# A change to a kernel

A Trainium2 kernel in raw Bass. Each change is traced through the code before it is run; then its result is given, and at the end why.

## The inputs

The reference program's inputs, by name, type and shape:

~~~text
x: float32 [1, 1024, 128]
ctx_1024: float32 [1, 6404, 128]
L0_attn_W_dq: float32 [128, 32]
L0_attn_W_uq: float32 [32, 128]
L0_attn_W_dkv: float32 [128, 32]
L0_attn_W_uk: float32 [32, 128]
L0_attn_W_uv: float32 [32, 128]
L0_attn_W_o: float32 [128, 128]
L0_xattn_Wq: float32 [128, 16, 8]
L0_xattn_Wk: float32 [128, 16, 8]
L0_xattn_Wv: float32 [128, 16, 8]
L0_xattn_Wo: float32 [16, 8, 128]
L0_ffn_w_gate: float32 [384, 128]
L0_ffn_w_up: float32 [384, 128]
L0_ffn_w_down: float32 [128, 384]
~~~

## The kernel

This version passes the check below. Parts that the changes do not touch are left out, as marked.

~~~python
from contextlib import ExitStack
import numpy as np
import concourse.bass as bass
from concourse import mybir
S, SC, D, H, DK, DC, FF = 1024, 6404, 128, 16, 8, 32, 384
P = 128
NT = S // P
NP = H // 2
KT = SC // P + 1
TAIL = SC - (KT - 1) * P
CH = 4
NCH = KT // CH
# ... lines 13 to 20 left out
BLOCKS = 24
HALF = 512
# ... lines 23 to 25 left out
MAGIC = 1.5 * 2.0 ** 23
MASKED = -1.0e38
SAFE = 40.0
EPS = 1e-5
def build(nc, x, ctx, wdq, wuq, wdkv, wuk, wuv, wo_s, wq, wk, wv, wo_x, wg, wu, wd,
          ident_in, mask_in, heads_in, out, force_exact=False):
    f32, bf16, i32 = mybir.dt.float32, mybir.dt.bfloat16, mybir.dt.int32
    ALU, ACT, AX = mybir.AluOpType, mybir.ActivationFunctionType, mybir.AxisListType
    ABSMAX = bass.bass_isa.ReduceOp.absmax
    st = ExitStack()
    with st:
        def sb(name, shape, dt=f32):
            return st.enter_context(nc.sbuf_tensor(name, shape, dt))
        def sem(name):
            return st.enter_context(nc.semaphore(name))
        q_dram = nc.dram_tensor("q_parts", (2, 3, P, S), bf16, kind="Internal").ap()
        ks_dram = nc.dram_tensor("self_k_parts", (3, P, S), bf16, kind="Internal").ap()
        kx_dram = nc.dram_tensor("ctx_k_parts", (3, P, KT * P), bf16, kind="Internal").ap()
        ident = sb("ident", [P, P])
        identb = sb("identb", [P, P], bf16)
# ... lines 46 to 52 stand in the diff
        w_uk = sb("w_uk", [DC, D])
        w_uv = sb("w_uv", [DC, D])
# ... lines 55 to 59 left out
        wraw = sb("wraw", [P, 9, P])
# ... lines 61 to 63 left out
        X = sb("X", [P, NT, D])
        XN = sb("XN", [P, NT, D])
# ... lines 66 to 72 stand in the diff
        QQ = sb("QQ", [P, H, S], bf16)
        KS = sb("KS", [ROWS, NP, S], bf16)
        KX = sb("KX", [ROWS, 3, NP, P], bf16)
        VS = sb("VS", [P, NT, 4, 4, 32])
# ... lines 77 to 79 left out
        OT = sb("OT", [P, 2, S])
# ... lines 81 to 92 left out
        col = sb("col", [P, 24])
        flag = sb("flag", [1, 1], i32)
        ps = st.enter_context(nc.psum_tensor("ps", [P, 8, HALF], f32))
        prf = PR[:].rearrange("p u a n -> p u (a n)")
# ... lines 97 to 103 stand in the diff
        sc, winv = (w[:].rearrange("p (b o) -> p b o", o=1).to_broadcast([P, 36, BLK]) for w in (wscale, wmax))
        names = """consts x_loaded weights_loaded ffn_w_loaded ctx_tail_loaded identb_ready
            n_used ctx_t_ready ctxT_ready k_ready k_copied k_rem k_part2 k_sq k_parts k_tail_stored v_ready v_copied n_ready n_copied
            w_ready w_t_ready w_t_copied pool_step pool_init dve_step q_stored q_spread ks_stored ks_spread
            lat_ready lat_copied qk_ready qk_first qk_parts vs_ready vs_copied m_scores m_reduced neg_parts neg_t neg_copied
            neg_rows self_ready self_exp self_pv self_out q_cleared xq_ready xq_first xq_parts xsq x_norm xq_stored
            bound_col bound_all bound_root flag_ready slow_loaded slow_scores slow_reduced slow_neg slow_t slow_copied
            slow_rows xs_ready x_exp x_pv x_out v_staged am_col am_all up_ready up_copied gate_ready gate_copied gate_q sig_raw sig_done
            oq_ready y_ready y_done out_stored""".split()
        s = {n: sem(n) for n in names}
        ctx_loaded = [sem(f"ctx_loaded{b}") for b in range(2)]
# ... lines 115 to 121 stand in the diff
        def fill_keys(eng, dst, src, done):
            for lo, n in KRUNS:
                eng.dma_start(dst[lo * 16:(lo + n) * 16], src[0:n].rearrange("i (r p) n -> (i r) p n", r=16)).then_inc(done, 16)
        def fill_queries(eng, k, done, at):
            for i, part_no in enumerate(QPART):
                for slot in range(2):
                    r = i * 16 + slot * 8
                    eng.dma_start(QQ[r:r + 8, slot:H:2, at],
                                  q_dram[k, part_no].rearrange("(s d p) n -> s d p n", s=2, d=DK)[slot, :, :, at]).then_inc(done, 16)
        def fill_shift(eng, hh, done):
            for i in range(3):
                eng.dma_start(QQ[SHIFT + i:SHIFT + i + 1, NP * hh:NP * hh + NP, :].rearrange("o h (t q) -> o (h t) q", q=P),
                              nT[:, hh, i, :]).then_inc(done, 16)
        def self_units():
            return [(hh, qb, kt, 4 * hh + p) for hh in range(2) for qb in range(2) for kt in range(4 * qb + 4) for p in range(4)]
# ... lines 137 to 142 stand in the diff
        @block.sync
        def _(sp):
            def load_chunk(c, b):
                src = ctx[0, 0:NCH * CH * P, :].rearrange("(c t p) d -> c p t d", p=P, t=CH)[bass.ds(c, 1)]
                sp.dma_start(C[:, b, :, :], src.rearrange("c p t d -> p (c t) d")).then_inc(ctx_loaded[b], 16)
            sp.dma_start(X[:], x[0].rearrange("(t p) d -> p t d", p=P)).then_inc(s["x_loaded"], 16)
            sp.dma_start(ident[:], ident_in).then_inc(s["consts"], 16)
            for dst, src in ((w_dq, wdq), (w_dkv, wdkv), (w_uq, wuq), (w_uk, wuk), (w_uv, wuv)):
                sp.dma_start(dst[:], src).then_inc(s["weights_loaded"], 16)
            sp.dma_start(mask[:], mask_in).then_inc(s["weights_loaded"], 16)
            for k, w in enumerate((wg, wu)):
                sp.dma_start(wraw[:, 3 * k:3 * k + 3, :], w.rearrange("(t p) i -> p t i", p=P)).then_inc(s["ffn_w_loaded"], 16)
            sp.dma_start(wraw[:, 6:9, :], wd.rearrange("o (t i) -> o t i", i=P)).then_inc(s["ffn_w_loaded"], 16)
            for dst, src in ((w_k, wk), (w_v, wv.rearrange("d n h -> d (n h)")), (w_q, wq)):
                sp.dma_start(dst[:], src).then_inc(s["weights_loaded"], 16)
            sp.dma_start(headsum[:], heads_in).then_inc(s["weights_loaded"], 16)
            sp.dma_start(w_ox[:], wo_x.rearrange("n h d -> (n h) d")).then_inc(s["weights_loaded"], 16)
            sp.dma_start(w_os[:], wo_s).then_inc(s["weights_loaded"], 16)
# ... lines 161 to 174 stand in the diff
                    load_chunk(2 * i + b, b)
            sp.wait_ge(s["ctx_t_ready"], NCH - 1)
            lo = NCH * CH * P
# ... lines 178 to 184 left out
            sp.wait_ge(k_stored, 16 * NCH)
# ... lines 186 to 188 left out
            for h in range(2):
                at = slice(h * HALF, h * HALF + HALF)
                sp.wait_ge(s["xq_parts"], h + 1)
                sp.dma_start(q_dram[1].rearrange("i p n -> p i n")[:, :, at], part[:, :, at]).then_inc(s["xq_stored"], 16)
# ... lines 193 to 220 left out
            for half in range(2):
                sp.wait_ge(s["y_done"], half + 1)
                sp.dma_start(ov[:, 4 * half:4 * half + 4, :], XN[:, 4 * half:4 * half + 4, :]).then_inc(s["out_stored"], 16)
            sp.wait_ge(s["out_stored"], 32)
        @block.gpsimd
        def _(pool):
            steps = [0]
            def step(ins):
# ... lines 229 to 242 stand in the diff
            pool.wait_ge(s["pool_init"], 1)
            step(pool.memset(VS[:], 0.0))
# ... lines 245 to 251 left out
            def key_parts(c, b, n, stored, count):
                pool.wait_ge(s["k_copied"], c + (1 + GRANT))
                pool.tensor_tensor(crem[:, 0:n], kf[:, 0:n], cpart[:, b, 0, 0:n], ALU.subtract).then_inc(s["k_rem"], 1)
                pool.wait_ge(s["k_part2"], c + 1)
                pool.tensor_tensor(cpart[:, b, 2, 0:n], crem[:, 0:n], cpart[:, b, 1, 0:n], ALU.subtract).then_inc(s["k_parts"], 1)
                pool.wait_ge(s["k_parts"], c + 1)
                pool.dma_start(kv[:, :, bass.ds(c * (CH * P), n)], cpart[:, b, :, 0:n]).then_inc(stored, 16)
                pool.wait_ge(stored, count)
            with pool.Fori(0, NCH // 2) as i:
                for b in range(2):
                    key_parts(2 * i + b, b, CH * P, k_stored, i * 32 + (16 * b + 16))
            key_parts(NCH, 0, REST, s["k_tail_stored"], 16)
# ... lines 264 to 296 stand in the diff
                               ps[:, 6 + t // 4, (t % 4) * P:(t % 4) * P + P].rearrange("p (j c d) -> p c j d", j=4, d=DK),
                               ACT.Copy).then_inc(s["vs_copied"], 1)
            def chunk(c, b, n, values):
                act.wait_ge(s["ctx_t_ready"], c + 1)
                act.activation(CT[:, b, 0:n], ps[:, 4, 0:n], ACT.Copy).then_inc(s["ctxT_ready"], 1)
                act.wait_ge(s["k_ready"], c + 1)
                act.wait_ge(s["k_rem"], c + GRANT)
                act.activation(kf[:, 0:n], ps[:, 5, 0:n], ACT.Copy)
                act.activation(cpart[:, b, 0, 0:n], ps[:, 5, 0:n], ACT.Copy).then_inc(s["k_copied"], 1)
                act.activation(csq[:, 0:n], ps[:, 5, 0:n], ACT.Square).then_inc(s["k_sq"], 1)
                act.wait_ge(s["k_rem"], c + (1 + GRANT))
                act.activation(cpart[:, b, 1, 0:n], crem[:, 0:n], ACT.Copy).then_inc(s["k_part2"], 1)
                act.wait_ge(s["v_ready"], c + 1)
                values()
# ... lines 311 to 317 stand in the diff
                        act.activation(V9[:, bass.ds((2 * i + b) * CH, CH), :, 0:8],
                                       ps[:, 6, :].rearrange("p (t h d) -> p t h d", t=CH, d=DK), ACT.Copy).then_inc(s["v_copied"], 1)
                    chunk(2 * i + b, b, CH * P, values)
            def last_values():
                act.activation(V9[:, KT - 3:KT - 1, :, 0:8],
                               ps[:, 6, 0:2 * P].rearrange("p (t h d) -> p t h d", t=2, d=DK), ACT.Copy)
                act.activation(V9[0:TAIL, KT - 1, :, 0:8], ps[0:TAIL, 6, 2 * P:3 * P].rearrange("p (h d) -> p h d", d=DK),
                               ACT.Copy).then_inc(s["v_copied"], 1)
            chunk(NCH, 0, REST, last_values)
            for g in range(3):
                act.wait_ge(s["w_t_ready"], g + 1)
                act.activation(wT[:, 3 * g:3 * g + 3, :], ps[:, 4 + g, 0:3 * P].rearrange("p (t i) -> p t i", i=P),
                               ACT.Copy).then_inc(s["w_t_copied"], 1)
            act.wait_ge(s["k_parts"], NCH + 1)
            for u, (hh, qb, kt, p) in enumerate(self_units()):
                lo = first_query(qb, kt)
# ... lines 334 to 340 stand in the diff
                    act.wait_ge(fin[k]["attnT"], half + 1)
                    act.activation(XT[:, half * 512:half * 512 + 512], ps[:, 2 * half, :], ACT.Copy).then_inc(fin[k]["attnTc"], 1)
            finish(0)
            norm(1)
# ... lines 345 to 354 stand in the diff
                    if p % 2 == 0 and not start:
                        act.wait_ge(s["x_pv"], half_of(base) + (p // 2 - 3))
                    b = 2 * ((UNITS * r + p) % 3)
                    act.activation(PR[:, p, :, :], ps[:, b:b + 2, :], ACT.Exp).then_inc(s["x_exp"], 1)
            for qb in range(2):
# ... lines 360 to 363 left out
                with act.Fori(1, KT // 3) as i:
                    for r in range(3):
# ... lines 366 to 372 stand in the diff
                    b = 2 * ((t + first) % 4)
                    act.activation(dst[:, t, :], ps[:, b:b + 2, :].rearrange("p b n -> p (b n)"), ACT.Copy).then_inc(copied, 1)
            for t in range(3):
                act.wait_ge(s["gate_q"], t + 1)
                act.activation(FB[:, t, :], GA[:, t, :], ACT.Sigmoid, scale=col[:, 14:15]).then_inc(s["sig_raw"], 1)
                act.wait_ge(s["sig_raw"], t + 1)
                act.activation(FB[:, t, :], FB[:, t, :], ACT.Copy, scale=65536.0, bias=MAGIC).then_inc(s["sig_done"], 1)
        @block.vector
        def _(dve):
            steps = [0]
            def step(ins):
                steps[0] += 1
                ins.then_inc(s["dve_step"], 1)
                dve.wait_ge(s["dve_step"], steps[0])
            def norm_stats(k, h):
                for t in range(4 * h, 4 * h + 4):
                    last = dve.bn_stats(stats[:, t, :], X[:, t, :])
                step(last)
                for t in range(4 * h, 4 * h + 4):
                    last = dve.bn_aggr(moments[:, t, :], stats[:, t, :])
# ... lines 393 to 406 stand in the diff
            norm_stats(0, 0)
            norm_stats(0, 1)
            norm_rows(0)
            dve.wait_ge(s["consts"], 16)
            dve.tensor_copy(identb[:], ident[:]).then_inc(s["identb_ready"], 1)
            for half in range(2):
                dve.wait_ge(s["lat_ready"], 2 * half + 2)
# ... lines 414 to 423 stand in the diff
            step(dve.reciprocal(wmax[:], wscale[:]))
            step(dve.tensor_tensor(wb, wb, winv, ALU.mult))
            step(dve.tensor_scalar(wraw[:], wraw[:], MAGIC, -MAGIC, ALU.add, ALU.add))
            step(dve.tensor_scalar(wraw[:], wraw[:], -WMAX - 1.0, WMAX, ALU.max, ALU.min))
            dve.tensor_tensor(wb, wb, sc, ALU.mult).then_inc(s["w_ready"], 1)
            def fold_norms(c, rows=HALF):
                dve.wait_ge(s["n_copied"], c + GRANT)
                dve.tensor_tensor(ksmax[:, 0:rows], ksmax[:, 0:rows], ksn[:, 0:rows], ALU.max).then_inc(s["n_used"], 1)
            def maxima(i, chunks):
                for v, (slot, qt, high, n) in enumerate(max_blocks()):
                    dve.wait_ge(s["m_scores"], i * BLOCKS + (v + 1))
                    dst = (mhigh[:, bass.ds(i * 2 + slot, 1), qt - 4:qt - 3].rearrange("p o t -> p (o t)") if high
                           else mx[:, bass.ds(i * (2 * NT) + (slot * NT + qt), 1)])
                    dve.reduce_max(dst, ps[:, v % 4, 0:n], AX.X).then_inc(s["m_reduced"], 1)
                    if v % (BLOCKS // 2) == BLOCKS // 2 - 2 and slot < chunks:
                        fold_norms(i * 2 + slot)
            def negatives(hh):
                dve.wait_ge(s["m_reduced"], (hh + 1) * (BLOCKS * NP // 2) + 4)
                at = slice(64 * hh, 64 * hh + 64)
# ... lines 443 to 447 left out
                dve.tensor_tensor(npart[:, 2, at], nrem[:, at], npart[:, 1, at], ALU.subtract).then_inc(s["neg_parts"], 1)
# ... lines 449 to 459 left out
            dve.wait_ge(s["n_used"], NCH + 2)
            step(dve.reduce_max(col[:, 0:1], ksmax[:], AX.X))
            def finish(k):
# ... lines 463 to 473 left out
                for h in range(2):
                    dve.wait_ge(fin[k]["y"], h + 1)
                    rows = X[:, 4 * h:4 * h + 4, :].rearrange("p t d -> p (t d)")
                    dve.tensor_tensor(rows, rows, ps[:, 2 * h + 1, :], ALU.add).then_inc(fin[k]["res"], 1)
# ... lines 478 to 480 left out
            for n, (hh, qb, groups) in enumerate(((0, 0, 8), (0, 1, 24), (1, 0, 32), (1, 1, 48))):
                dve.wait_ge(s["self_pv"], groups)
                dve.tensor_copy(OT[:, hh, qb * HALF:qb * HALF + HALF], ps[:, 6 + qb, :]).then_inc(s["self_out"], 1)
            finish(0)
# ... lines 485 to 493 stand in the diff
            dve.wait_ge(s["bound_root"], 1)
            step(dve.tensor_scalar(col[:, 4:5], col[:, 3:4], -1.0 if force_exact else SAFE, None, ALU.is_gt))
            step(dve.tensor_copy(flag[:], col[0:1, 4:5]))
            step(dve.tensor_scalar(col[:, 5:6], col[:, 4:5], -1.0, 1.0, ALU.mult, ALU.add))
# ... lines 498 to 508 stand in the diff
                dve.memset(mx[:], -3.0e38).then_inc(s["slow_reduced"], 4)
                def fold(t, n):
                    with dve.Fori(0, NP) as i:
                        for sl in range(2):
# ... lines 513 to 515 left out
                            dve.tensor_reduce(mtmp[:], ps[:, 2 * sl:2 * sl + 2, :].rearrange("p b (t n) -> p (b t) n", n=P)[:, :, 0:n],
                                              AX.X, ALU.max).then_inc(s["slow_reduced"], 1)
# ... lines 518 to 524 left out
                dve.tensor_scalar(npart[:, 0, :], mx[:], -1.0, None, ALU.mult).then_inc(s["slow_neg"], 1)
                dve.wait_ge(s["slow_neg"], 1)
                dve.scalar_tensor_tensor(nrem[:], mx[:], -1.0, npart[:, 0, :], ALU.mult, ALU.subtract).then_inc(s["slow_neg"], 1)
# ... lines 528 to 530 left out
                dve.tensor_tensor(npart[:, 2, :], nrem[:], npart[:, 1, :], ALU.subtract).then_inc(s["slow_neg"], 1)
                dve.wait_ge(s["slow_t"], 1)
                dve.tensor_copy(nT[:], ps[0:64, 0:2, :].bitcast(bf16)[:, :, 0:3 * P].rearrange("p h (i q) -> p h i q", i=3)).then_inc(s["slow_copied"], 1)
            def stage(step_no, src, r):
                if step_no is not None:
                    dve.wait_ge(s["x_pv"], step_no * 4 - 8)
                dve.tensor_copy(VX[:, r, :, :, 0:9], src.rearrange("p (j c) d -> p c j d", j=4)).then_inc(s["v_staged"], 1)
            for qb in range(2):
# ... lines 539 to 543 left out
                dve.wait_ge(s["x_pv"], (qb + 1) * KT * UNITS // 2)
                dve.tensor_copy(OT[:, :, qb * HALF:qb * HALF + HALF], ps[:, 6:8, :]).then_inc(s["x_out"], 1)
# ... lines 546 to 552 stand in the diff
                nred[0] += 1
                dve.wait_ge(s["am_all"], nred[0])
                if unit is None:
                    step(dve.tensor_scalar(col[:, to:to + 1], col[:, 9:10], 1.0 / QMAX, 1e-12, ALU.mult, ALU.max))
                    step(dve.reciprocal(col[:, factor:factor + 1], col[:, to:to + 1]))
# ... lines 558 to 562 left out
            def rounded(t, src, factor=11):
                return dve.tensor_scalar(t, src, col[:, factor:factor + 1], MAGIC, ALU.mult, ALU.add)
            def clipped(t):
                return dve.tensor_scalar(t, t, MAGIC + QMAX, -MAGIC, ALU.min, ALU.add)
            dve.wait_ge(ln[2]["norm"], 2)
            dve.tensor_reduce(col[:, 8:9], XN[:], AX.XY, ALU.max, apply_absolute_value=True).then_inc(s["am_col"], 1)
            scale_of(10, 11)
            for h in range(2):
                dve.wait_ge(ln[2]["T"], h + 1)
                step(rounded(XT[:, halves[h]], ps[:, h, :]))
# ... lines 573 to 615 stand in the diff
                dve.scalar_tensor_tensor(XN[:, xs, :], ps[:, 4 + half, :].rearrange("p (t d) -> p t d", t=4), col[:, 16:17],
                                         X[:, xs, :], ALU.mult, ALU.add).then_inc(s["y_done"], 1)
        @block.tensor
        def _(pe):
            mm = pe.matmul
            def norm_t(k):
                for t in range(NT):
                    if t % 4 == 0:
                        pe.wait_ge(ln[k]["norm"], t // 4 + 1)
                    last = pe.transpose(ps[:, t // 4, (t % 4) * P:(t % 4) * P + P], XN[:, t, :], ident[:])
                    if t % 4 == 3:
                        last.then_inc(ln[k]["T"], 1)
# ... lines 628 to 630 left out
            for half in range(2):
                pe.wait_ge(ln[0]["copied"], half + 1)
                xt = XT[:, half * 512:half * 512 + 512]
                mm(ps[0:DC, 4 + half, :], w_dkv[:], xt, start=True, stop=True).then_inc(s["lat_ready"], 1)
# ... lines 635 to 644 stand in the diff
                if t % 4 == 3:
                    last.then_inc(s["vs_ready"], 1)
            def chunk_step(k, c, b, n, tiles):
                if k in (0, 1):
                    if k == 0:
                        pe.wait_ge(s["ctxT_ready"], c + GRANT)
# ... lines 651 to 655 left out
                elif k == 2:
                    pe.wait_ge(s["ctxT_ready"], c + (1 + GRANT))
                    pe.wait_ge(s["k_sq"], c + GRANT)
                    mm(ps[:, 5, 0:n], w_k[:], CT[:, b, 0:n], start=True, stop=True).then_inc(s["k_ready"], 1)
                elif k < 7:
                    if k == 3:
                        pe.wait_ge(s["v_copied"], c + GRANT)
# ... lines 663 to 667 left out
                else:
                    pe.wait_ge(s["k_sq"], c + (1 + GRANT))
                    pe.wait_ge(s["n_copied"], c + GRANT)
                    mm(ps[:, 7, 0:n], headsum[:], csq[:, 0:n], start=True, stop=True).then_inc(s["n_ready"], 1)
            def max_block(i, v):
                slot, qt, high, n = max_blocks()[v]
                pe.wait_ge(s["m_reduced"], i * BLOCKS + (v + 1))
                if isinstance(i, int):
                    lhs, rhs = QQ[0:SELF_ROWS, 2 * i + slot, qt * P:qt * P + P], KS[0:SELF_ROWS, i, :]
                else:
                    lhs = QQ[0:SELF_ROWS, bass.ds(i * 2 + slot, 1), qt * P:qt * P + P].rearrange("r o q -> r (o q)")
                    rhs = KS[0:SELF_ROWS, bass.ds(i, 1), :].rearrange("r o k -> r (o k)")
                diag = high or qt < 4
                last = mm(ps[:, v % 4, 0:n], lhs, rhs[:, HALF * high:HALF * high + n], start=True, stop=not diag)
                if diag:
                    last = mm(ps[:, v % 4, n - P:n], identb[:], mask[:, 1, :], start=False, stop=True)
                last.then_inc(s["m_scores"], 1)
            def negs(banks, done):
# ... lines 686 to 688 left out
                last.then_inc(done, 1)
            pe.wait_ge(s["q_spread"], 192)
            pe.wait_ge(s["ks_spread"], KLOAD)
            pe.wait_ge(s["vs_copied"], NT)
# ... lines 693 to 709 left out
            with pe.Fori(NP // 2, NCH // 2) as i:
                pair(i)
            pe.wait_ge(s["ctx_tail_loaded"], 32)
            for v in range(BLOCKS):
# ... lines 714 to 740 stand in the diff
                        last = mm(bank[:, lo:lo + P], identb[:], mask[:, 0, :], start=False, stop=True)
                last.then_inc(s["self_ready"], 1)
# ... lines 743 to 746 left out
            def four_heads(v, pair, lo, start=False, stop=False, at=None, bank=None):
                at = pair if at is None else at
                place = pair // 2
                odd = place % 2
                bank = 6 + place // 2 if bank is None else bank
                for h in range(2 * pair, 2 * pair + 4):
                    c = h % 4
                    last = mm(ps[32 * c:32 * c + 32, bank, lo:HALF], window(v, h), PR[:, at + h // 2 - pair, h % 2, lo:HALF],
                              start=start and not odd, stop=bool(stop and odd))
                return last
# ... lines 757 to 767 stand in the diff
                    hh, qb, kt, p = units[2 * (g - LAG)]
                    if hh == 1 and (kt, p) == (0, 4):
                        pe.wait_ge(s["self_out"], qb + 1)
                    if (hh, qb, kt, p) == (0, 1, 0, 0):
# ... lines 772 to 777 stand in the diff
                    for a in range(2):
                        for t in range(4):
                            last = pe.transpose(ps[:, 2 * h + a, t * P:t * P + P], OT[:, a, (4 * h + t) * P:(4 * h + t) * P + P], ident[:])
# ... lines 781 to 793 left out
            for half in range(2):
                pe.wait_ge(ln[1]["copied"], half + 1)
                mm(ps[:, 4 + half, :], w_q[:], XT[:, half * 512:half * 512 + 512], start=True, stop=True).then_inc(s["xq_ready"], 1)
            for half in range(2):
                pe.wait_ge(s["xsq"], half + 1)
# ... lines 799 to 873 left out
            pe.wait_ge(ln[2]["copied"], 2)
# ... lines 875 to 895 left out
def kernel(**inputs):
# ... lines 897 to 900 left out
    at = np.arange(P)
# ... lines 902 to 906 left out
    for name in _INS:
# ... lines 908 to 912 left out
        args.append(nc.dram_tensor(f"in_{name}", a.shape, mybir.dt.from_np(a.dtype), kind="ExternalInput").ap())
    for name, a in (("ident", np.eye(P, dtype=np.float32)), ("masks", masks.astype(ml_dtypes.bfloat16)),
                    ("heads", heads.astype(ml_dtypes.bfloat16))):
        arrays[f"const_{name}"] = a
        args.append(nc.dram_tensor(f"const_{name}", a.shape, mybir.dt.from_np(a.dtype), kind="ExternalInput").ap())
    args.append(nc.dram_tensor("out", (1, S, D), mybir.dt.float32, kind="ExternalOutput").ap())
# ... lines 919 to 921 left out
~~~

## The check

Each version is built for the chip and then run in the instruction-level simulator with its race detector on. The run must end, and the outputs must be finite and agree with the reference within bounds. A version can fail by a data race, a semaphore race, a deadlock, NaN or inf, wrong values, a read of memory that it has not written, or a refusal by the build. The simulator fills memory that was never written with NaN and refuses most reads of bytes that still belong to an earlier tile.

## Change 1, to the kernel above

~~~diff
--- before.py
+++ after.py
@@ -46,7 +46,6 @@
         mask = sb("mask", [P, 2, P], bf16)
         headsum = sb("headsum", [P, P], bf16)
         zeros = sb("zeros", [P, P], bf16)
-        eps = sb("eps", [P, 1])
         w_dq = sb("w_dq", [D, DC])
         w_uq = sb("w_uq", [DC, D])
         w_dkv = sb("w_dkv", [D, DC])
@@ -66,7 +65,6 @@
         XT = sb("XT", [D, S])
         stats = sb("stats", [P, NT, 6])
         moments = sb("moments", [P, NT, 2])
-        std = sb("std", [P, NT])
         rstd = sb("rstd", [P, NT])
         part = sb("part", [P, 3, S], bf16)
         kpart = sb("kpart", [P, 3, S], bf16)
@@ -97,7 +95,7 @@
         lat = prf[0:DC, 0:2, :]
         crem, kf = prf[:, 2, 0:HALF], prf[:, 3, 0:HALF]
         csq = prf[:, 2, HALF:S].bitcast(bf16)[:, 0:HALF]
-        rem, qf = OT[:, 0, :], OT[:, 1, :]
+        rem = OT[:, 0, :]
         UP, GA = prf[:, 0:3, :], prf[:, 3:6, :]
         FB = QQ[:, 0:6, :].bitcast(f32).rearrange("p (t a) s -> p t (a s)", t=3)
         wb = wraw[:].rearrange("p t (b i) -> p (t b) i", i=BLK)
@@ -115,7 +113,7 @@
         kx_loaded = [sem(f"kx_loaded{b}") for b in range(3)]
         k_stored = sem("k_stored")
         xq_spread = [sem(f"xq_spread{h}") for h in range(2)]
-        ln = [{n: sem(f"ln{k}_{n}") for n in ("var", "std", "norm", "T", "copied")} for k in range(3)]
+        ln = [{n: sem(f"ln{k}_{n}") for n in ("var", "rstd", "norm", "T", "copied")} for k in range(3)]
         fin = [{n: sem(f"fin{k}_{n}") for n in ("back", "attn", "attnT", "attnTc", "y", "res")} for k in range(2)]
         granted = ("ctxT_ready", "k_sq", "k_copied", "k_rem", "v_copied", "n_copied")
         GRANT = 1
@@ -137,6 +135,9 @@
         def max_blocks():
             return [(slot, qt, high, min(HALF, (qt + 1) * P - HALF * high))
                     for slot in range(2) for qt in (4, 0, 5, 1, 6, 2, 7, 3) for high in range(1 + qt // 4)]
+        EARLY = BLOCKS // 6 * 2
+        def self_bank(u):
+            return 4 if u < EARLY else 2 * (u % 3)
         def first_query(qb, kt):
             return max(0, kt * P - qb * HALF)
         block = st.enter_context(nc.Block())
@@ -161,14 +162,14 @@
             for b in range(2):
                 load_chunk(b, b)
             sp.wait_ge(s["qk_parts"], 1)
+            sp.dma_start(q_dram[0].rearrange("i p n -> p i n"), part[:]).then_inc(s["q_stored"], 16)
+            sp.wait_ge(s["qk_parts"], 2)
             sp.dma_start(ks_dram.rearrange("i p n -> p i n"), kpart[:]).then_inc(s["ks_stored"], 16)
-            sp.wait_ge(s["qk_parts"], 2)
-            sp.dma_start(q_dram[0].rearrange("i p n -> p i n"), part[:]).then_inc(s["q_stored"], 16)
             sp.wait_ge(s["pool_init"], 1)
+            sp.wait_ge(s["q_stored"], 16)
+            fill_queries(sp, 0, s["q_spread"], slice(0, S))
             sp.wait_ge(s["ks_stored"], 16)
             fill_keys(sp, KS[:], ks_dram, s["ks_spread"])
-            sp.wait_ge(s["q_stored"], 16)
-            fill_queries(sp, 0, s["q_spread"], slice(0, S))
             with sp.Fori(1, NCH // 2) as i:
                 for b in range(2):
                     sp.wait_ge(s["ctx_t_ready"], 2 * i + (b - 1))
@@ -229,14 +230,21 @@
                 steps[0] += 1
                 ins.then_inc(s["pool_step"], 1)
                 pool.wait_ge(s["pool_step"], steps[0])
-            step(pool.memset(eps[:], EPS))
             step(pool.memset(ksn[:], 0.0))
             step(pool.memset(ksmax[:], 0.0))
+            def norm(k):
+                for h in range(2):
+                    at = slice(4 * h, 4 * h + 4)
+                    pool.wait_ge(ln[k]["var"], h + 1)
+                    pool.tensor_scalar(rstd[:, at], moments[:, at, 1:2].rearrange("p t o -> p (t o)"), EPS, -0.5,
+                                       ALU.add, ALU.pow).then_inc(ln[k]["rstd"], 1)
+                    pool.wait_ge(ln[k]["rstd"], h + 1)
             for n in granted:
                 pool.memset(zeros[:], 0.0).then_inc(s[n], GRANT)
                 pool.wait_ge(s[n], GRANT)
             pool.memset(zeros[:], 0.0).then_inc(s["m_reduced"], 4)
             pool.wait_ge(s["m_reduced"], 4)
+            norm(0)
             step(pool.memset(QQ[SHIFT:ROWS, :, :].bitcast(f32), TWO_ONES))
             step(pool.memset(QQ[0:SELF_ROWS, :, :].bitcast(i32), 0))
             pool.memset(KS[SHIFT:SELF_ROWS].bitcast(f32), TWO_ONES).then_inc(s["pool_init"], 1)
@@ -264,33 +272,31 @@
             pool.wait_ge(s["self_ready"], len(self_units()))
             pool.memset(QQ[SHIFT:ROWS - 1, :, :].bitcast(i32), 0).then_inc(s["q_cleared"], 1)
             pool.wait_ge(s["q_cleared"], 1)
+            norm(1)
             pool.wait_ge(s["bound_col"], 1)
             pool.partition_all_reduce(col[:, 2:3], col[:, 1:2], P, ABSMAX).then_inc(s["bound_all"], 1)
+            pool.wait_ge(s["bound_all"], 1)
+            pool.tensor_scalar(col[:, 3:4], col[:, 2:3], 0.5, None, ALU.pow).then_inc(s["bound_root"], 1)
+            pool.wait_ge(s["bound_root"], 1)
+            norm(2)
             for k in range(5):
                 pool.wait_ge(s["am_col"], k + 1)
                 pool.partition_all_reduce(col[:, 9:10], col[:, 8:9], P, ABSMAX).then_inc(s["am_all"], 1)
         @block.scalar
         def _(act):
-            def norm(k, copies=True):
-                for h in range(2):
-                    act.wait_ge(ln[k]["var"], h + 1)
-                    at = slice(4 * h, 4 * h + 4)
-                    act.activation(std[:, at], moments[:, at, 1:2].rearrange("p t o -> p (t o)"), ACT.Sqrt, bias=eps[:]).then_inc(ln[k]["std"], 1)
-                if copies:
-                    for half in range(2):
-                        act.wait_ge(ln[k]["T"], half + 1)
-                        act.activation(XT[:, half * 512:half * 512 + 512], ps[:, half, :], ACT.Copy).then_inc(ln[k]["copied"], 1)
-            act.wait_ge(s["pool_step"], 1)
+            def norm(k):
+                for half in range(2):
+                    act.wait_ge(ln[k]["T"], half + 1)
+                    act.activation(XT[:, half * 512:half * 512 + 512], ps[:, half, :], ACT.Copy).then_inc(ln[k]["copied"], 1)
             norm(0)
             for half in range(2):
                 act.wait_ge(s["lat_ready"], 2 * half + 1)
                 act.activation(lat[:, 1, half * 512:half * 512 + 512], ps[0:DC, 4 + half, :], ACT.Copy).then_inc(s["lat_copied"], 1)
             act.wait_ge(s["qk_ready"], 1)
+            act.activation(part[:, 0, :], ps[:, 0:2, :].rearrange("p b n -> p (b n)"), ACT.Copy, scale=DK ** -0.5).then_inc(s["qk_first"], 1)
+            act.wait_ge(s["qk_ready"], 2)
             act.activation(kpart[:, 0, :], ps[:, 2:4, :].rearrange("p b n -> p (b n)"), ACT.Copy).then_inc(s["qk_first"], 1)
-            act.wait_ge(s["qk_ready"], 2)
-            act.activation(qf, ps[:, 0:2, :].rearrange("p b n -> p (b n)"), ACT.Copy, scale=DK ** -0.5)
-            act.activation(part[:, 0, :], ps[:, 0:2, :].rearrange("p b n -> p (b n)"), ACT.Copy, scale=DK ** -0.5).then_inc(s["qk_first"], 1)
-            act.wait_ge(s["pool_step"], 7)
+            act.wait_ge(s["pool_step"], 6)
             for t in range(NT):
                 act.wait_ge(s["vs_ready"], t // 4 + 1)
                 act.activation(VS[:, t, :, :, 0:8],
@@ -311,7 +317,7 @@
                 act.wait_ge(s["n_ready"], c + 1)
                 act.wait_ge(s["n_used"], c + 1)
                 act.activation(ksn[:, 0:n], ps[:, 7, 0:n], ACT.Copy).then_inc(s["n_copied"], 1)
-            act.wait_ge(s["pool_step"], 10)
+            act.wait_ge(s["pool_step"], 9)
             with act.Fori(0, NCH // 2) as i:
                 for b in range(2):
                     def values():
@@ -334,7 +340,7 @@
                 act.wait_ge(s["self_ready"], u + 1)
                 if u % 2 == 0 and u >= 8:
                     act.wait_ge(s["self_pv"], u // 2 - 3)
-                b = 2 * (u % 3)
+                b = self_bank(u)
                 act.activation(PR[:, u % 8, :, lo:HALF], ps[:, b:b + 2, lo:HALF], ACT.Exp).then_inc(s["self_exp"], 1)
             def finish(k):
                 for half in range(2):
@@ -345,10 +351,7 @@
             for h in range(2):
                 at = slice(h * HALF, h * HALF + HALF)
                 act.wait_ge(s["xq_ready"], h + 1)
-                act.activation(part[:, 0, at], ps[:, 4 + h, :], ACT.Copy, scale=DK ** -0.5)
-                act.activation(qf[:, at], ps[:, 4 + h, :], ACT.Copy, scale=DK ** -0.5).then_inc(s["xq_first"], 1)
-            act.wait_ge(s["bound_all"], 1)
-            act.activation(col[:, 3:4], col[:, 2:3], ACT.Sqrt).then_inc(s["bound_root"], 1)
+                act.activation(part[:, 0, at], ps[:, 4 + h, :], ACT.Copy, scale=DK ** -0.5).then_inc(s["xq_first"], 1)
             def exp_tile(base, r, start=False):
                 for p in range(UNITS):
                     act.wait_ge(s["xs_ready"], base + (p + 1))
@@ -366,7 +369,6 @@
                         half_of = lambda v: i * (3 * UNITS // 2) + (qb * KT + r) * UNITS // 2
                         exp_tile(i * (3 * UNITS) + (qb * KT + r) * UNITS, r)
             finish(1)
-            norm(2, copies=False)
             for ready, dst, first, copied in ((s["up_ready"], UP, 0, s["up_copied"]), (s["gate_ready"], GA, 3, s["gate_copied"])):
                 for t in range(3):
                     act.wait_ge(ready, t + 1)
@@ -393,14 +395,20 @@
                 last.then_inc(ln[k]["var"], 1)
             def norm_rows(k):
                 for h in range(2):
-                    dve.wait_ge(ln[k]["std"], h + 1)
-                    step(dve.reciprocal(rstd[:, 4 * h:4 * h + 4], std[:, 4 * h:4 * h + 4]))
+                    dve.wait_ge(ln[k]["rstd"], h + 1)
                     for t in range(4 * h, 4 * h + 4):
                         last = dve.tensor_scalar(XN[:, t, :], X[:, t, :], moments[:, t, 0:1], rstd[:, t:t + 1],
                                                  ALU.subtract, ALU.mult)
                     last.then_inc(ln[k]["norm"], 1)
-            def other_parts(dst, src, done, at=slice(0, S)):
-                step(dve.tensor_tensor(rem[:, at], src, dst[:, 0, at], ALU.subtract))
+            def mark(ins):
+                steps[0] += 1
+                ins.then_inc(s["dve_step"], 1)
+                return steps[0]
+            def after(count):
+                dve.wait_ge(s["dve_step"], count)
+            def rest(src, scale, dst, at=slice(0, S)):
+                step(dve.scalar_tensor_tensor(rem[:, at], src, scale, dst[:, 0, at], ALU.mult, ALU.subtract))
+            def other_parts(dst, done, at=slice(0, S)):
                 step(dve.tensor_copy(dst[:, 1, at], rem[:, at]))
                 dve.tensor_tensor(dst[:, 2, at], rem[:, at], dst[:, 1, at], ALU.subtract).then_inc(done, 1)
             dve.wait_ge(s["x_loaded"], 16)
@@ -414,10 +422,12 @@
                 last = dve.tensor_copy(lat[:, 0, half * 512:half * 512 + 512], ps[0:DC, 2 + half, :])
             last.then_inc(s["lat_copied"], 1)
             dve.wait_ge(s["qk_first"], 1)
-            other_parts(kpart[:], ps[:, 2:4, :].rearrange("p b n -> p (b n)"), s["qk_parts"])
+            rest(ps[:, 0:2, :].rearrange("p b n -> p (b n)"), DK ** -0.5, part[:])
+            other_parts(part[:], s["qk_parts"])
             dve.wait_ge(s["qk_parts"], 1)
             dve.wait_ge(s["qk_first"], 2)
-            other_parts(part[:], qf, s["qk_parts"])
+            rest(ps[:, 2:4, :].rearrange("p b n -> p (b n)"), 1.0, kpart[:])
+            other_parts(kpart[:], s["qk_parts"])
             dve.wait_ge(s["ffn_w_loaded"], 48)
             step(dve.tensor_reduce(wmax[:], wb, AX.X, ALU.max, apply_absolute_value=True))
             step(dve.tensor_scalar(wscale[:], wmax[:], 1.0 / WMAX, 1e-12, ALU.mult, ALU.max))
@@ -485,9 +495,11 @@
             halves = [slice(h * HALF, h * HALF + HALF) for h in range(2)]
             dve.wait_ge(s["xq_first"], 1)
             dve.tensor_tensor(kpart[:, 0, halves[0]], part[:, 0, halves[0]], part[:, 0, halves[0]], ALU.mult).then_inc(s["xsq"], 1)
-            other_parts(part[:], qf[:, halves[0]], s["xq_parts"], halves[0])
+            rest(ps[:, 4, :], DK ** -0.5, part[:], halves[0])
+            other_parts(part[:], s["xq_parts"], halves[0])
             dve.wait_ge(s["xq_first"], 2)
             dve.tensor_tensor(kpart[:, 0, halves[1]], part[:, 0, halves[1]], part[:, 0, halves[1]], ALU.mult).then_inc(s["xsq"], 1)
+            rest(ps[:, 5, :], DK ** -0.5, part[:], halves[1])
             dve.wait_ge(s["x_norm"], 1)
             step(dve.reduce_max(col[:, 4:5], ps[:, 6:8, :].rearrange("p b n -> p (b n)"), AX.X))
             dve.tensor_scalar(col[:, 1:2], col[:, 4:5], col[:, 0:1], 1.03, ALU.mult, ALU.mult).then_inc(s["bound_col"], 1)
@@ -498,11 +510,11 @@
             step(dve.scalar_tensor_tensor(col[:, 6:7], col[:, 3:4], -1.0, col[:, 5:6], ALU.mult, ALU.mult))
             step(dve.tensor_scalar(col[:, 6:7], col[:, 6:7], -1.0, None, ALU.add))
             step(dve.tensor_scalar(col[:, 7:8], ident[:, ROWS - 1:ROWS], col[:, 6:7], 1.0, ALU.mult, ALU.add))
-            dve.wait_ge(s["pool_step"], 12)
+            dve.wait_ge(s["pool_step"], 11)
             rows = KX[SHIFT:ROWS].rearrange("r b p n -> r (b p n)")
             dve.tensor_scalar(rows, rows, col[SHIFT:ROWS, 7:8], None, ALU.mult).then_inc(s["flag_ready"], 1)
             dve.wait_ge(s["xq_parts"], 1)
-            other_parts(part[:], qf[:, halves[1]], s["xq_parts"], halves[1])
+            other_parts(part[:], s["xq_parts"], halves[1])
             dve.wait_ge(s["flag_ready"], 1)
             exact = dve.value_load(flag[0:1, 0:1], min_val=0, max_val=1)
             with dve.If(exact > 0):
@@ -546,7 +558,7 @@
             finish(1)
             nred = [0]
             def absmax(src, n):
-                step(dve.tensor_reduce(col[:, 20 + n:21 + n], src, AX.X, ALU.max, apply_absolute_value=True))
+                return dve.tensor_reduce(col[:, 20 + n:21 + n], src, AX.X, ALU.max, apply_absolute_value=True)
             def to_all():
                 dve.reduce_max(col[:, 8:9], col[:, 20:23], AX.X).then_inc(s["am_col"], 1)
             def scale_of(to, factor, unit=None):
@@ -573,43 +585,59 @@
                 clipped(XT[:, halves[h]]).then_inc(ln[2]["copied"], 1)
             for t in range(3):
                 dve.wait_ge(s["up_copied"], t + 1)
-                absmax(UP[:, t, :], t)
+                step(absmax(UP[:, t, :], t))
             to_all()
             scale_of(12, 19, unit=col[:, 10:11])
             for t in range(3):
                 dve.wait_ge(s["gate_copied"], t + 1)
-                absmax(GA[:, t, :], t)
+                step(absmax(GA[:, t, :], t))
                 if t < 2:
                     step(rounded(UP[:, t, :], UP[:, t, :], 19))
             to_all()
             step(clipped(UP[:, 0, :]))
             step(clipped(UP[:, 1, :]))
             scale_of(14, 11, unit=col[:, 10:11])
+            marks = [mark(rounded(GA[:, t, :], GA[:, t, :])) for t in range(3)]
             for t in range(3):
-                step(rounded(GA[:, t, :], GA[:, t, :]))
+                after(marks[t])
                 clipped(GA[:, t, :]).then_inc(s["gate_q"], 1)
             dve.wait_ge(s["gate_q"], 3)
             step(dve.tensor_scalar(col[:, 17:18], col[:, 14:15], 1.0 / 65536.0, None, ALU.mult))
-            for t in range(3):
-                dve.wait_ge(s["sig_done"], t + 1)
-                step(dve.tensor_scalar(FB[:, t, :], FB[:, t, :], MAGIC + 65535.0, -MAGIC, ALU.min, ALU.add))
-                step(dve.scalar_tensor_tensor(GA[:, t, :], GA[:, t, :], col[:, 17:18], FB[:, t, :], ALU.mult, ALU.mult))
-                absmax(GA[:, t, :], t)
+            for t in range(4):
+                if t < 3:
+                    dve.wait_ge(s["sig_done"], t + 1)
+                    clip = mark(dve.tensor_scalar(FB[:, t, :], FB[:, t, :], MAGIC + 65535.0, -MAGIC, ALU.min, ALU.add))
+                if t:
+                    after(product)
+                    largest = mark(absmax(GA[:, t - 1, :], t - 1))
+                if t < 3:
+                    after(clip)
+                    product = mark(dve.scalar_tensor_tensor(GA[:, t, :], GA[:, t, :], col[:, 17:18], FB[:, t, :], ALU.mult, ALU.mult))
+            after(largest)
             to_all()
             step(rounded(UP[:, 2, :], UP[:, 2, :], 19))
             step(clipped(UP[:, 2, :]))
             scale_of(15, 11)
+            marks = [mark(rounded(GA[:, t, :], GA[:, t, :])) for t in range(3)]
             for t in range(3):
-                step(rounded(GA[:, t, :], GA[:, t, :]))
-                step(clipped(GA[:, t, :]))
-                step(dve.tensor_tensor(GA[:, t, :], GA[:, t, :], UP[:, t, :], ALU.mult))
-                absmax(GA[:, t, :], t)
+                after(marks[t])
+                marks[t] = mark(clipped(GA[:, t, :]))
+            for t in range(3):
+                after(marks[t])
+                marks[t] = mark(dve.tensor_tensor(GA[:, t, :], GA[:, t, :], UP[:, t, :], ALU.mult))
+            for t in range(3):
+                after(marks[t])
+                marks[t] = mark(absmax(GA[:, t, :], t))
+            after(marks[2])
             to_all()
             step(dve.tensor_scalar(col[:, 18:19], col[:, 15:16], col[:, 12:13], None, ALU.mult))
             scale_of(16, 11, unit=col[:, 18:19])
+            marks = [mark(rounded(GA[:, :, at], GA[:, :, at])) for at in halves[:1]]
             for h in range(2):
-                step(rounded(GA[:, :, halves[h]], GA[:, :, halves[h]]))
+                after(marks[h])
                 clipped(GA[:, :, halves[h]]).then_inc(s["oq_ready"], 1)
+                if h == 0:
+                    marks.append(mark(rounded(GA[:, :, halves[1]], GA[:, :, halves[1]])))
             for half in range(2):
                 dve.wait_ge(s["y_ready"], half + 1)
                 xs = slice(4 * half, 4 * half + 4)
@@ -635,10 +663,10 @@
                 mm(ps[0:DC, 2 + half, :], w_dq[:], xt, start=True, stop=True).then_inc(s["lat_ready"], 1)
             pe.wait_ge(s["lat_copied"], 3)
             for half in range(2):
-                last = mm(ps[:, 2 + half, :], w_uk[:], lat[:, 1, half * 512:half * 512 + 512], start=True, stop=True)
+                last = mm(ps[:, half, :], w_uq[:], lat[:, 0, half * 512:half * 512 + 512], start=True, stop=True)
             last.then_inc(s["qk_ready"], 1)
             for half in range(2):
-                last = mm(ps[:, half, :], w_uq[:], lat[:, 0, half * 512:half * 512 + 512], start=True, stop=True)
+                last = mm(ps[:, 2 + half, :], w_uk[:], lat[:, 1, half * 512:half * 512 + 512], start=True, stop=True)
             last.then_inc(s["qk_ready"], 1)
             for t in range(NT):
                 last = mm(ps[:, 6 + t // 4, (t % 4) * P:(t % 4) * P + P], lat[:, 1, t * P:t * P + P], w_uv[:], start=True, stop=True)
@@ -714,27 +742,23 @@
                 max_block(NCH // 2, v)
                 if v in AT:
                     chunk_step(AT.index(v), NCH, 0, REST, [(0, P), (1, P), (2, TAIL)])
-            pe.wait_ge(s["w_ready"], 1)
-            pe.wait_ge(s["v_copied"], NCH + 1 + GRANT)
-            for v in range(BLOCKS):
-                max_block(NCH // 2 + 1, v)
-                if v < 9:
-                    last = pe.transpose(ps[:, 4 + v // 3, (v % 3) * P:(v % 3) * P + P], wraw[:, v, :], ident[:])
-                    if v % 3 == 2:
+                if v == BLOCKS // 2:
+                    pe.wait_ge(s["w_ready"], 1)
+                    pe.wait_ge(s["v_copied"], NCH + 1 + GRANT)
+                if BLOCKS // 2 <= v < BLOCKS // 2 + 9:
+                    w = v - BLOCKS // 2
+                    last = pe.transpose(ps[:, 4 + w // 3, (w % 3) * P:(w % 3) * P + P], wraw[:, w, :], ident[:])
+                    if w % 3 == 2:
                         last.then_inc(s["w_t_ready"], 1)
-            pe.wait_ge(s["w_t_copied"], 3)
-            pe.wait_ge(s["n_copied"], NCH + 1 + GRANT)
-            pe.wait_ge(s["m_reduced"], BLOCKS * NP + 4)
-            pe.wait_ge(s["neg_rows"], 48)
             def self_scores(u, hh, qb, kt, p):
-                if u >= 3:
-                    pe.wait_ge(s["self_exp"], u - 2)
+                if u:
+                    pe.wait_ge(s["self_exp"], u if u <= EARLY else max(EARLY, u - 2))
                 if (hh, qb, kt, p) == (1, 0, 0, 4):
                     pe.wait_ge(s["neg_rows"], 96)
                 lo = first_query(qb, kt)
                 diag = kt >= 4 * qb
                 for a in range(2):
-                    bank = ps[:, 2 * (u % 3) + a, :]
+                    bank = ps[:, self_bank(u) + a, :]
                     last = mm(bank[:, lo:HALF], KS[0:SELF_ROWS, p, kt * P:kt * P + P], QQ[0:SELF_ROWS, 2 * p + a, qb * HALF + lo:qb * HALF + HALF],
                               start=True, stop=not diag)
                     if diag:
@@ -757,11 +781,11 @@
             units = self_units()
             LAG = 2
             groups = len(units) // 2
-            for g in range(groups + LAG):
+            def self_group(g):
                 if g < groups:
                     for u in (2 * g, 2 * g + 1):
                         self_scores(u, *units[u])
-                if g == LAG:
+                if g == EARLY // 2 + 1:
                     pe.wait_ge(s["neg_parts"], 2)
                     negs([(1, 7)], s["neg_t"])
                 if g >= LAG:
@@ -772,6 +796,17 @@
                         pe.wait_ge(s["neg_copied"], 2)
                     pe.wait_ge(s["self_exp"], 2 * (g - LAG) + 2)
                     four_heads(VS[:, kt], p, first_query(qb, kt), kt == 0, kt == 4 * qb + 3, at=2 * (g - LAG) % 8, bank=6 + qb).then_inc(s["self_pv"], 1)
+            for v in range(BLOCKS):
+                max_block(NCH // 2 + 1, v)
+                if v == 1:
+                    pe.wait_ge(s["w_t_copied"], 3)
+                    pe.wait_ge(s["n_copied"], NCH + 1 + GRANT)
+                    pe.wait_ge(s["neg_rows"], 48)
+                if v % 6 == 5:
+                    self_group(v // 6)
+            pe.wait_ge(s["m_reduced"], BLOCKS * NP + 4)
+            for g in range(EARLY // 2, groups + LAG):
+                self_group(g)
             def finish(k, out_ready, before, w):
                 for h in range(2):
                     pe.wait_ge(out_ready, before + h + 1)
~~~

### Trace

1. The diff in order, one line each.
- `eps`, `std` and `qf` go. `rem` stays on OT[:,0,:].
- `ln` gets "rstd" in place of "std". EARLY and `self_bank` are new.
- sync: part→q_dram now hangs on qk_parts 1, kpart→ks_dram on 2; the query fill precedes the key fill.
- gpsimd: one step fewer, norm(0..2) by pow into rstd, and a pow root of col 2 into col 3.
- scalar: Sqrts gone, part before kpart, pool_step waits 7→6 and 10→9, `self_bank(u)`.
- vector: waits rstd, `rest` reads PSUM banks 0:2, 2:4, 4, 5; pool_step 12→11; mark/after in the FFN tail.
- tensor: w_uq and w_uk swap order; w transposes move into the tail max loop at v 12..20; self groups 0..3 move into the last max loop.

2. Pool counts. Only `step(pool.memset(eps...))` left, so VS is step 5, was 6. The consumers drop by one each: 6, 9, 11. Norm, granted and root operations use their own semaphores and add nothing to pool_step. Consistent.

3. Can Pool's rstd race? DVE bn_aggr increments var, Pool waits `ln[k]["var"], h + 1`, writes rstd[:, at], and DVE waits rstd h+1. For k=1 the overwrite could meet norm_rows(0)'s reads. But `step(last)` in norm_stats(1) completes after those DVE reads, and the Trainium skill says the VectorE queue is strict FIFO; var follows. Operands are SBUF fp32, legal for Pool. The skill does not say whether Pool takes pow; var + EPS is positive and col 2 is an absolute maximum, so neither gives NaN.

4. Could Pool's new waits close a cycle? norm(1) follows q_cleared and needs only finish(0) on DVE, PE and Act. bound_col comes later on DVE, after norm_rows(1). norm(2) follows bound_root, and the first am_col follows `ln[2]["norm"]`. Order matches DVE's. Act's norm(1) still copies XT; norm(2) had no copies on Act, so nothing is lost.

5. Opening projections. PE waits lat_copied 3 (Act twice, DVE once), then writes banks 0,1 and 2,3. Act copies 0:2 into part, qk_first 1; DVE then reads 0:2 while Act reads 2:4: disjoint banks. DVE waits qk_first 2 before 2:4. rem is rewritten only after `dve.wait_ge(s["qk_parts"], 1)`. The first instruction has in0 in PSUM and in1 in SBUF, one PSUM input. Value: fl(src·scale) − bf16 part, as before.

6. Does PE's first max block overwrite banks 0..3 under DVE, given four m_reduced grants? PE waits q_spread 192 and ks_spread; these follow q_stored (qk_parts 1) and ks_stored (qk_parts 2), after both PSUM reads. Sync stores part and kpart in matching order, and both fills come after pool_init. Closed.

7. Cross queries. DVE reads bank 4 after xq_first 1 and bank 5 after 2; Act is done with each, and x_norm sits in 6:8. rem half 1 stays in OT[:,0,512:1024] until `other_parts(part[:], s["xq_parts"], halves[1])`; nothing printed between writes OT. The bank-5 read is stepped before flag_ready, and PE must have flag_ready before it can use the scaled KX rows; that PE wait is in left-out lines.

8. w transposes. NCH = 12, and at v = 12 of block set 6 PE waits v_copied 14 = grant 1 + 13 chunks. Question: are the tail's value steps issued by then? AT is left out. Each `pair(i)` set of 24 blocks carries two chunks, and DVE folds there at v = 10 and 22, one chunk per 12 blocks, so the printed rhythm puts AT below 12. Act's reads of banks 4, 5 and 6 precede v_copied. w_ready is incremented by DVE before any maxima. Nine transposes at v = 12..20 fill 4, 5, 6, three each, giving w_t_ready 1, 2, 3.

9. Last max loop. At v = 1 PE waits w_t_copied 3, n_copied 14, neg_rows 48. neg_rows 48 is heads 0..7; negatives(0) needs m_reduced 100, reached after set 3. The copying lines are partly left out, but PE's four-set split ahead of `pe.Fori(NP // 2, ...)` places them earlier. Blocks of set 7 read heads 14, 15, so the shift rows of heads 0..7 do not disturb them.

10. Self groups by hand. EARLY = 24//6·2 = 8. v = 5: u 0,1 in banks 4,5; u 1 waits self_exp 1. v = 11: u 2,3. v = 17: g = 2, u 4,5, then bank 6 pv after self_exp 2. v = 23: g = 3, u 6,7. Max blocks use 0..3 only. After m_reduced 196: u 8 in bank 4 waits 8, u 9 in bank 0 waits 8, u 10 in bank 2 waits 8, u 11 in bank 4 waits 9, which is u 8's exp. u 12 in bank 0 waits 10, u 9's exp. Last u 95, bank 4, waits 93, covering u 92. Act uses the same `self_bank`.

11. Cycles there? Exp 8 waits self_pv 1, from g = 2; exp 10 waits 2, from g = 3. negs in bank 7 at g = 5 waits neg_parts 2 after all maxima, which PE has issued. Bank 7 pv begins at g = 10 behind neg_copied 2. Act enters exps after k_parts 13, so crem and kf in PR are finished; csq is finished by n_ready.

12. FFN tail. mark counts stay in DVE order. t=0: clip, product GA0; t=1: clip, after product, absmax GA0, after clip, product GA1; t=3: absmax GA2, then after(largest) before to_all. The three-way loops wait each own mark; absmax 2 is awaited last. Final halves: marks[0], clipped h0, marks[1] appended, clipped h1. No index is missing. Sigmoid's GA read ends before sig_done, before the product write.

13. Weighing. No fault follows from the printed lines. The riskiest access is u 0's write to banks 4,5 beside the max blocks, closed by `pe.wait_ge(s["w_t_copied"], 3)` at v = 1. The remaining doubt is the unseen AT, a possible deadlock, and Pool pow. The forecast is a pass.

Verdict before the run: it passes the check (chance of passing: 83 in 100).

### Result

The version was refused by the build.

~~~text
AssertionError: tensor_scalar on nc.gpsimd: op0=add and op1=pow must each be one of bypass, add, subtract, mult, max, min, is_equal, is_gt, is_ge, is_le, is_lt, the Pool engine's TENSOR_SCALAR op set (neuron-cc: NCC_IXCG966 "Instruction engine check failed (Pool)"; a bit-vector op pair is a Vector-engine-only form there, NCC_IBIR766). not_equal and the bit-vector ops run on nc.vector.tensor_scalar; divide, pow, mod and abs_max on neither engine's tensor_scalar
  line 954, in kernel: build(nc, *args)
  line 226, in build: @block.gpsimd
  line 247, in _: norm(0)
  line 239, in norm: pool.tensor_scalar(rstd[:, at], moments[:, at, 1:2].rearrange("p t o -> p (t o)"), EPS, -0.5,
~~~

## Trying a fix

Step 3 left open whether Pool takes pow. The message answers at `norm(0)`, line 247, and line 239, whose quoted statement is cut after -0.5: `tensor_scalar` on Pool refuses op0=add with op1=pow. Moving the root from `ACT.Sqrt` to this call set it off. The same slip stands in the bound root, `col[:, 2:3], 0.5, None, ALU.pow`, not reached by the build. The message also bars pow from the Vector `tensor_scalar`, so changing engine alone cannot help. A repair can put both roots on Scalar, and form 1/std by `dve.reciprocal`, as in the passing kernel. As in the passing kernel, that brings back `eps` and `std`. Setting `eps` on Vector, before the `var` increment that Scalar awaits, keeps the Pool counts 6, 9 and 11.

~~~diff
--- before.py
+++ after.py
@@ -47,4 +47,5 @@
         headsum = sb("headsum", [P, P], bf16)
         zeros = sb("zeros", [P, P], bf16)
+        eps = sb("eps", [P, 1])
         w_dq = sb("w_dq", [D, DC])
         w_uq = sb("w_uq", [DC, D])
@@ -66,4 +67,5 @@
         stats = sb("stats", [P, NT, 6])
         moments = sb("moments", [P, NT, 2])
+        std = sb("std", [P, NT])
         rstd = sb("rstd", [P, NT])
         part = sb("part", [P, 3, S], bf16)
@@ -114,5 +116,5 @@
         k_stored = sem("k_stored")
         xq_spread = [sem(f"xq_spread{h}") for h in range(2)]
-        ln = [{n: sem(f"ln{k}_{n}") for n in ("var", "rstd", "norm", "T", "copied")} for k in range(3)]
+        ln = [{n: sem(f"ln{k}_{n}") for n in ("var", "std", "norm", "T", "copied")} for k in range(3)]
         fin = [{n: sem(f"fin{k}_{n}") for n in ("back", "attn", "attnT", "attnTc", "y", "res")} for k in range(2)]
         granted = ("ctxT_ready", "k_sq", "k_copied", "k_rem", "v_copied", "n_copied")
@@ -233,11 +235,4 @@
             step(pool.memset(ksn[:], 0.0))
             step(pool.memset(ksmax[:], 0.0))
-            def norm(k):
-                for h in range(2):
-                    at = slice(4 * h, 4 * h + 4)
-                    pool.wait_ge(ln[k]["var"], h + 1)
-                    pool.tensor_scalar(rstd[:, at], moments[:, at, 1:2].rearrange("p t o -> p (t o)"), EPS, -0.5,
-                                       ALU.add, ALU.pow).then_inc(ln[k]["rstd"], 1)
-                    pool.wait_ge(ln[k]["rstd"], h + 1)
             for n in granted:
                 pool.memset(zeros[:], 0.0).then_inc(s[n], GRANT)
@@ -245,5 +240,4 @@
             pool.memset(zeros[:], 0.0).then_inc(s["m_reduced"], 4)
             pool.wait_ge(s["m_reduced"], 4)
-            norm(0)
             step(pool.memset(QQ[SHIFT:ROWS, :, :].bitcast(f32), TWO_ONES))
             step(pool.memset(QQ[0:SELF_ROWS, :, :].bitcast(i32), 0))
@@ -273,11 +267,6 @@
             pool.memset(QQ[SHIFT:ROWS - 1, :, :].bitcast(i32), 0).then_inc(s["q_cleared"], 1)
             pool.wait_ge(s["q_cleared"], 1)
-            norm(1)
             pool.wait_ge(s["bound_col"], 1)
             pool.partition_all_reduce(col[:, 2:3], col[:, 1:2], P, ABSMAX).then_inc(s["bound_all"], 1)
-            pool.wait_ge(s["bound_all"], 1)
-            pool.tensor_scalar(col[:, 3:4], col[:, 2:3], 0.5, None, ALU.pow).then_inc(s["bound_root"], 1)
-            pool.wait_ge(s["bound_root"], 1)
-            norm(2)
             for k in range(5):
                 pool.wait_ge(s["am_col"], k + 1)
@@ -285,8 +274,13 @@
         @block.scalar
         def _(act):
-            def norm(k):
-                for half in range(2):
-                    act.wait_ge(ln[k]["T"], half + 1)
-                    act.activation(XT[:, half * 512:half * 512 + 512], ps[:, half, :], ACT.Copy).then_inc(ln[k]["copied"], 1)
+            def norm(k, copies=True):
+                for h in range(2):
+                    act.wait_ge(ln[k]["var"], h + 1)
+                    at = slice(4 * h, 4 * h + 4)
+                    act.activation(std[:, at], moments[:, at, 1:2].rearrange("p t o -> p (t o)"), ACT.Sqrt, bias=eps[:]).then_inc(ln[k]["std"], 1)
+                if copies:
+                    for half in range(2):
+                        act.wait_ge(ln[k]["T"], half + 1)
+                        act.activation(XT[:, half * 512:half * 512 + 512], ps[:, half, :], ACT.Copy).then_inc(ln[k]["copied"], 1)
             norm(0)
             for half in range(2):
@@ -353,4 +347,6 @@
                 act.wait_ge(s["xq_ready"], h + 1)
                 act.activation(part[:, 0, at], ps[:, 4 + h, :], ACT.Copy, scale=DK ** -0.5).then_inc(s["xq_first"], 1)
+            act.wait_ge(s["bound_all"], 1)
+            act.activation(col[:, 3:4], col[:, 2:3], ACT.Sqrt).then_inc(s["bound_root"], 1)
             def exp_tile(base, r, start=False):
                 for p in range(UNITS):
@@ -370,4 +366,5 @@
                         exp_tile(i * (3 * UNITS) + (qb * KT + r) * UNITS, r)
             finish(1)
+            norm(2, copies=False)
             for ready, dst, first, copied in ((s["up_ready"], UP, 0, s["up_copied"]), (s["gate_ready"], GA, 3, s["gate_copied"])):
                 for t in range(3):
@@ -396,5 +393,6 @@
             def norm_rows(k):
                 for h in range(2):
-                    dve.wait_ge(ln[k]["rstd"], h + 1)
+                    dve.wait_ge(ln[k]["std"], h + 1)
+                    step(dve.reciprocal(rstd[:, 4 * h:4 * h + 4], std[:, 4 * h:4 * h + 4]))
                     for t in range(4 * h, 4 * h + 4):
                         last = dve.tensor_scalar(XN[:, t, :], X[:, t, :], moments[:, t, 0:1], rstd[:, t:t + 1],
@@ -413,4 +411,5 @@
                 dve.tensor_tensor(dst[:, 2, at], rem[:, at], dst[:, 1, at], ALU.subtract).then_inc(done, 1)
             dve.wait_ge(s["x_loaded"], 16)
+            step(dve.memset(eps[:], EPS))
             norm_stats(0, 0)
             norm_stats(0, 1)
~~~

Both printed pow calls are gone, and Scalar and Vector compute the roots and reciprocals in the places the passing kernel used. `eps` completes before the first `var`, and Pool step counts stay put. `eps` and `std` take 36 bytes per partition that fitted before. The reordered projections, early self groups and marks remain, none yet run; the left-out AT could still hide a deadlock at v = 12. That is the main doubt, so a pass is likely but not sure. Chance of passing: 82 in 100.

The patched version passed the check.

The run confirms that, with both pow calls removed, the version builds and passes in the simulator; it was not run on a chip. The patch cures the fault for the check. The run shows that roots on Scalar are enough, not that a repair needs them there. It gives up Pool's roots and the removal of `eps` and `std`, and Scalar again waits for `bound_all` before the cross exponentials. The other reorderings passed with it, though none was tested alone. Setting `eps` on Vector adds one waited step before the statistics.

## Why change 1 failed

The build message decides the case: it lists the operations that a Pool `tensor_scalar` may take and excludes pow. The refusal comes while the program is assembled, so no semaphore value, schedule or data plays a part. Before the change these lines were safe because Scalar took the roots with `ACT.Sqrt` and Vector formed the inverse with `reciprocal`; neither needed pow.

On a chip. The build refuses this version, so no program exists and nothing reaches a chip.

The trace in hindsight. Step 3 went wrong. It found the operands "legal for Pool" by memory and dtype, and weighed the operation for its numeric result. Whether the engine accepts pow was left open and followed by an argument about NaN. Step 13 named "Pool pow" as a doubt and still forecast a pass.

The diff showed where to look. `ALU.pow` appears in its two added Pool instructions, while the removed lines did the same work with `ACT.Sqrt` and `dve.reciprocal`. In the printed lines no other instruction uses pow, so nothing printed of the passing kernel vouched for it.

The recounts in steps 2, 8, 9 and 10 hold: EARLY 8, NCH 12, waits 14, 100, 196 and 93. The other doubt of step 13, a deadlock from the left-out AT, did not show: the patched version keeps the wait at v = 12 and ran to the end.

To carry over. When a change moves arithmetic to another engine or another instruction, check each ALU op against the set that the instruction permits on that engine, separately from operand memory, dtype and numeric range. An op that no line of the passing kernel uses on that engine is an open question that should weigh on the forecast.
